# A change to a kernel

A Trainium2 kernel in raw Bass. Each change is traced through the code before it is run; then its result is given, and at the end why.

## The inputs

From the reference program:

~~~python
kernel_name = 'mk_cond_resid_d1_seqx_r4_2056f0'
_drawn_inputs = setup_inputs
def setup_inputs(seed: int=0):
    np.random.seed(seed)
    _w = jnp.asarray
    def _rec_inputs():
        import jax
        import jax.numpy as jnp
        _rk = jax.random.key(seed)
        x = -0.000125 + 0.9999 * jax.random.normal(jax.random.fold_in(_rk, 1), (32, 256, 256), jnp.float32)
        _lenS = 256 - jax.random.randint(jax.random.fold_in(_rk, 7), (32,), 0, max(1, 256 // 4) + 1, jnp.int32)
        _lenS2 = 256 - jax.random.randint(jax.random.fold_in(_rk, 8), (32,), 0, max(1, 256 // 4) + 1, jnp.int32)
        itok_B_0_15 = jax.random.randint(jax.random.fold_in(_rk, 11), (32,), 0, 16, jnp.int32)
        return (x, itok_B_0_15)
    x, itok_B_0_15 = _rec_inputs()
    def _L0_cond_setup():
        import jax, jax.numpy as jnp
        import numpy as np
        B, N, DIM = (32, 256, 256)
        HID = 1024
        PART = 64
        OUT = 256
        SHARED = OUT - PART
        E = 16
        key = jax.random.key(seed)
        ks = jax.random.split(key, 8)
        s = 0.02
        return {'x': jax.random.normal(ks[0], (B, N, DIM), dtype=jnp.float32), 'indices': jax.random.randint(ks[1], (B,), 0, E, dtype=jnp.int64), 'fc1_w': jax.random.normal(ks[2], (HID, DIM), dtype=jnp.float32) * s, 'fc1_b': jnp.zeros((HID,), dtype=jnp.float32), 'fc2_w': jax.random.normal(ks[3], (SHARED, HID), dtype=jnp.float32) * s, 'fc2_b': jnp.zeros((SHARED,), dtype=jnp.float32), 'experts_w': jax.random.normal(ks[4], (E, PART, HID), dtype=jnp.float32) * s, 'experts_b': jnp.zeros((E, PART), dtype=jnp.float32)}
    _L0_cond_all = _L0_cond_setup()
    _L0_cond_in = {k: v for k, v in _L0_cond_all.items() if k in ('fc1_w', 'fc1_b', 'fc2_w', 'fc2_b', 'experts_w', 'experts_b')}
    del _L0_cond_all
    return {'x': x, 'itok_B_0_15': itok_B_0_15, 'L0_cond_fc1_w': _L0_cond_in['fc1_w'], 'L0_cond_fc1_b': _L0_cond_in['fc1_b'], 'L0_cond_fc2_w': _L0_cond_in['fc2_w'], 'L0_cond_fc2_b': _L0_cond_in['fc2_b'], 'L0_cond_experts_w': _L0_cond_in['experts_w'], 'L0_cond_experts_b': _L0_cond_in['experts_b']}
def setup_inputs(seed=0):
    import zlib
    import numpy as np
    out = dict(_drawn_inputs(seed))
    spreads = {'L0_cond_fc1_b': (0.0, 0.1), 'L0_cond_fc2_b': (0.0, 0.1), 'L0_cond_experts_b': (0.0, 0.1)}
    factors = {}
    for name, (base, spread) in spreads.items():
        noise = np.random.default_rng([zlib.crc32(name.encode()), seed]).standard_normal(out[name].shape)
        drawn = base * np.exp(spread * noise) if base else spread * noise
        out[name] = jnp.asarray(drawn.astype(out[name].dtype))
    for name, factor in factors.items():
        out[name] = (out[name] * factor).astype(out[name].dtype)
    return out
~~~

## The kernel

This version passes the check below.

~~~python
from contextlib import ExitStack
import concourse.bass as bass
from concourse import mybir
FP32 = mybir.dt.float32
FP32R = mybir.dt.float32r
ALU = mybir.AluOpType
ACT = mybir.ActivationFunctionType
HI, LO = 0, 1
def cond_mlp_residual(nc, x, index, fc1_w, fc1_b, fc2_w, fc2_b, experts_w, experts_b, out):
    P = 128
    ROWS, SEQ, DIM = x.shape
    HID = fc1_w.shape[0]
    SHARED = fc2_w.shape[0]
    E, PART = experts_w.shape[0], experts_w.shape[1]
    OUT = SHARED + PART
    B = 2
    T = SEQ // P
    TILES = B * T
    TOK = TILES * P
    BLOCKS = ROWS // B
    D = DIM // P
    K = HID // P
    HALF = K // 2
    BANK = 512
    FC1_BANKS = 4
    x_blocks = x.rearrange("(n b) (p t) d -> n p b (t d)", b=B, t=T)
    out_blocks = out.rearrange("(n b) (p t) d -> n p b (t d)", b=B, t=T)
    ctx = ExitStack()
    with ctx:
        def sbuf(name, shape, dtype=FP32):
            return ctx.enter_context(nc.sbuf_tensor(name, shape, dtype))
        def psum(name, shape):
            return ctx.enter_context(nc.psum_tensor(name, shape, FP32))
        def sem(name):
            return ctx.enter_context(nc.semaphore(name))
        w1t = sbuf("w1t", [P, D, 2, HID], FP32R)
        w2t = sbuf("w2t", [P, 2, B, K, 2 * OUT], FP32R)
        xt = sbuf("xt", [P, 2, D, 2, TOK], FP32R)
        ht = sbuf("ht", [P, 2, 2, K, TOK], FP32R)
        gelu = sbuf("gelu", [P, 2, 2 * TOK])
        x_in = sbuf("x_in", [P, 2, B, T * DIM])
        resid = sbuf("resid", [P, 2, B, T * DIM])
        e_in = sbuf("e_in", [P, 2, HID])
        w2_in = sbuf("w2_in", [P, 2, HID])
        bias = sbuf("bias", [P, 2, B, OUT])
        ident = sbuf("ident", [P, P])
        b1_in = sbuf("b1_in", [K, P])
        b1 = sbuf("b1", [P, K])
        index_sb = sbuf("index_sb", [1, ROWS], mybir.dt.int32)
        w1_in = resid[:, :, :, :].rearrange("p a b (t d) -> p (a b t) d", d=DIM)
        fc1_ps = psum("fc1_ps", [P, FC1_BANKS, BANK])
        acc_ps = psum("acc_ps", [P, 2, BANK])
        tr_ps = psum("tr_ps", [P, 2, BANK])
        w1_loaded = [sem(f"w1_loaded{n}") for n in range(2)]
        w2_loaded = sem("w2_loaded")
        b1_loaded = sem("b1_loaded")
        b2_loaded = sem("b2_loaded")
        index_loaded = sem("index_loaded")
        x_loaded = [sem(f"x_loaded{n}") for n in range(2)]
        e_loaded = [sem(f"e_loaded{n}") for n in range(2)]
        be_loaded = [sem(f"be_loaded{n}") for n in range(2)]
        stored = [sem(f"stored{n}") for n in range(2)]
        ident_zeroed = sem("ident_zeroed")
        ident_ready = sem("ident_ready")
        tr_filled = sem("tr_filled")
        tr_hi = sem("tr_hi")
        tr_lo = sem("tr_lo")
        acc_filled = sem("acc_filled")
        acc_hi = sem("acc_hi")
        acc_drained = sem("acc_drained")
        fc1_filled = sem("fc1_filled")
        gelu_done = sem("gelu_done")
        h_hi = sem("h_hi")
        h_lo = sem("h_lo")
        w2_copied = sem("w2_copied")
        resid_ready = sem("resid_ready")
        cross_added = sem("cross_added")
        TR_W1 = {(0, 0): 0, (0, 1): 1, (1, 0): 4, (1, 1): 5}
        TR_X0, TR_E0, TR_X1, TR_FIRST = 2, 6, 8, 10
        ACC_FIRST = 1 + K // 2
        PAIRS = (BLOCKS - 4) // 2
        block = ctx.enter_context(nc.Block())
        @block.sync
        def _(sp):
            def expert_numbers(row):
                return [sp.value_load(index_sb[0:1, bass.ds(row + b, 1)], min_val=0, max_val=E - 1)
                        for b in range(B)]
            def load_experts(par, experts):
                for b, e in enumerate(experts):
                    sp.dma_start(e_in[b * PART:(b + 1) * PART, par, :],
                                 experts_w[bass.ds(e, 1), :, :].rearrange("o p h -> (o p) h"))\
                        .then_inc(e_loaded[par], 16)
                    sp.dma_start(bias[:, par, b, SHARED:OUT],
                                 experts_b[bass.ds(e, 1), :].to_broadcast([P, PART]))\
                        .then_inc(be_loaded[par], 16)
            def load_x(i, par):
                sp.dma_start(x_in[:, par, :, :], x_blocks[i]).then_inc(x_loaded[par], 16)
            def step(i, par, x_ahead=True, e_ahead=True):
                nxt = 1 - par
                if e_ahead:
                    experts = expert_numbers(B * (i + 2))
                    sp.wait_ge(tr_filled, TR_FIRST + 4 * i - 2)
                    load_experts(par, experts)
                if x_ahead:
                    sp.wait_ge(tr_filled, TR_FIRST + 4 * i)
                    sp.wait_ge(resid_ready, i + 2)
                    load_x(i + 3, nxt)
                for b in range(B):
                    sp.wait_ge(acc_drained, ACC_FIRST + TILES * i + T * (b + 1))
                    sp.dma_start(out_blocks[i][:, b, :], resid[:, par, b, :])\
                        .then_inc(stored[par], 16)
            w1_v = fc1_w.rearrange("(c p) d -> p c d", p=P)
            sp.dma_start(w1_in[:, 0:HALF, :], w1_v[:, 0:HALF, :]).then_inc(w1_loaded[0], 16)
            sp.dma_start(w1_in[:, HALF:K, :], w1_v[:, HALF:K, :]).then_inc(w1_loaded[1], 16)
            sp.dma_start(w2_in[:, 0, :], fc2_w[0:P, :]).then_inc(w2_loaded, 16)
            sp.dma_start(w2_in[0:SHARED - P, 1, :], fc2_w[P:SHARED, :]).then_inc(w2_loaded, 16)
            sp.wait_ge(index_loaded, 16)
            load_experts(0, expert_numbers(0))
            load_x(1, 1)
            load_experts(1, expert_numbers(B))
            sp.wait_ge(tr_filled, TR_X0 + 2)
            sp.wait_ge(resid_ready, 1)
            load_x(2, 0)
            step(0, 0)
            with sp.Fori(0, PAIRS) as m:
                step(2 * m + 1, 1)
                step(2 * m + 2, 0)
            step(BLOCKS - 3, 1, x_ahead=False)
            step(BLOCKS - 2, 0, x_ahead=False, e_ahead=False)
            step(BLOCKS - 1, 1, x_ahead=False, e_ahead=False)
            for par in range(2):
                sp.wait_ge(stored[par], 16 * B * BLOCKS // 2)
        @block.gpsimd
        def _(pool):
            def residual(i, par, use):
                pool.wait_ge(x_loaded[par], 16 * (use + 1))
                pool.wait_ge(be_loaded[par], 16 * B * (use + 1))
                pool.wait_ge(stored[par], 16 * B * use)
                nc.gpsimd.tensor_tensor(
                    resid[:, par, :, :].rearrange("p b (t d) -> p b t d", t=T),
                    x_in[:, par, :, :].rearrange("p b (t d) -> p b t d", t=T),
                    bias[:, par, :, :].unsqueeze(2).to_broadcast([P, B, T, OUT]),
                    ALU.add).then_inc(resid_ready, 1)
            nc.gpsimd.memset(ident[:, :], 0.0).then_inc(ident_zeroed, 1)
            pool.wait_ge(ident_zeroed, 1)
            nc.gpsimd.affine_select(out=ident[:, :], in_=ident[:, :], compare_op=ALU.not_equal,
                                    fill=1.0, base=0, pattern=[[-1, P]], channel_multiplier=1)\
                .then_inc(ident_ready, 1)
            pool.wait_ge(tr_filled, TR_W1[1, 1] + 1)
            pool.wait_ge(b2_loaded, 16 * 2 * B)
            residual(0, 0, 0)
            pool.wait_ge(acc_drained, ACC_FIRST)
            for par, b in ((0, 1), (1, 0), (1, 1)):
                for part in (HI, LO):
                    cols = slice(part * OUT, part * OUT + SHARED)
                    nc.gpsimd.tensor_copy(w2t[:, par, b, :, cols],
                                          w2t[:, 0, 0, :, cols].bitcast(FP32))\
                        .then_inc(w2_copied, 1)
            residual(1, 1, 0)
            with pool.Fori(0, PAIRS) as m:
                residual(2 * m + 2, 0, m + 1)
                residual(2 * m + 3, 1, m + 1)
            residual(BLOCKS - 2, 0, BLOCKS // 2 - 1)
            residual(BLOCKS - 1, 1, BLOCKS // 2 - 1)
        @block.scalar
        def _(act):
            def transposed_hi(dst, src, n):
                act.wait_ge(tr_filled, n + 1)
                nc.scalar.activation(dst, src, ACT.Copy).then_inc(tr_hi, 1)
            def experts_hi(par, n, half, bank):
                transposed_hi(
                    w2t[:, par, :, half * HALF:(half + 1) * HALF, SHARED:OUT],
                    tr_ps[:, bank, :].rearrange("p (k b c) -> p b k c", k=HALF, b=B), n)
            def x_hi(par, n, d, bank):
                transposed_hi(xt[:, par, d, HI, :], tr_ps[:, bank, :], n)
            def w1_hi(half, d):
                n = TR_W1[half, d]
                transposed_hi(w1t[:, d, HI, half * HALF * P:(half + 1) * HALF * P],
                              tr_ps[:, n % 2, :], n)
            def shared_hi(f):
                act.wait_ge(acc_filled, f + 1)
                k = 2 * (f - 1)
                nc.scalar.activation(
                    w2t[:, 0, 0, k:k + 2, 0:SHARED],
                    acc_ps[:, f % 2, :].rearrange("p (k c) -> p k c", k=2)[:, :, 0:SHARED],
                    ACT.Copy).then_inc(acc_hi, 1)
            def chunk(i, par, j):
                n = K * i + j
                r = j // 2
                act.wait_ge(fc1_filled, n + 1)
                if j % 2 == 0 and not (isinstance(i, int) and i == 0 and r < 2):
                    act.wait_ge(h_lo, HALF * i + r - 1)
                half = slice((j % 2) * TOK, (j % 2 + 1) * TOK)
                nc.scalar.activation(gelu[:, r % 2, half], fc1_ps[:, j % FC1_BANKS, :],
                                     ACT.Gelu, bias=b1[:, j:j + 1]).then_inc(gelu_done, 1)
                if j % 2 == 1:
                    act.wait_ge(gelu_done, n + 1)
                    nc.scalar.activation(
                        ht[:, par, HI, 2 * r:2 * r + 2, :].rearrange("p k t -> p (k t)"),
                        gelu[:, r % 2, :], ACT.Copy).then_inc(h_hi, 1)
            def step(i, par, x_ahead=True):
                first = TR_FIRST + 4 * i
                for j in range(K):
                    if j in (0, 2):
                        experts_hi(1 - par, first + j // 2, j // 2, j // 2)
                    if j in (4, 6) and x_ahead:
                        x_hi(par, first + j // 2, j // 2 - 2, j // 2 - 2)
                    chunk(i + 1, 1 - par, j)
            act.dma_start(index_sb[:, :], index.rearrange("(o n) -> o n", o=1))\
                .then_inc(index_loaded, 16)
            act.dma_start(x_in[:, 0, :, :], x_blocks[0]).then_inc(x_loaded[0], 16)
            act.dma_start(b1_in[:, :], fc1_b.rearrange("(k p) -> k p", p=P))\
                .then_inc(b1_loaded, 16)
            for par in range(2):
                for b in range(B):
                    act.dma_start(bias[:, par, b, 0:SHARED],
                                  fc2_b.rearrange("(o n) -> o n", o=1).to_broadcast([P, SHARED]))\
                        .then_inc(b2_loaded, 16)
            w1_hi(0, 0)
            w1_hi(0, 1)
            for d in range(D):
                x_hi(0, TR_X0 + d, d, d)
            act.wait_ge(acc_drained, 1)
            for j in range(K):
                if j == 1:
                    w1_hi(1, 0)
                    w1_hi(1, 1)
                if j in (3, 4, 5, 6):
                    shared_hi(j - 2)
                if j == 6:
                    experts_hi(0, TR_E0, 0, 0)
                if j == 7:
                    experts_hi(0, TR_E0 + 1, 1, 1)
                chunk(0, 0, j)
            for d in range(D):
                x_hi(1, TR_X1 + d, d, d)
            step(0, 0)
            with act.Fori(0, PAIRS) as m:
                step(2 * m + 1, 1)
                step(2 * m + 2, 0)
            step(BLOCKS - 3, 1)
            step(BLOCKS - 2, 0, x_ahead=False)
        @block.vector
        def _(dve):
            def transposed_lo(dst, src, hi, n):
                dve.wait_ge(tr_hi, n + 1)
                nc.vector.tensor_tensor(dst, src, hi.bitcast(FP32), ALU.subtract)\
                    .then_inc(tr_lo, 1)
            def experts_lo(par, n, half, bank):
                ks = slice(half * HALF, (half + 1) * HALF)
                transposed_lo(
                    w2t[:, par, :, ks, OUT + SHARED:2 * OUT],
                    tr_ps[:, bank, :].rearrange("p (k b c) -> p b k c", k=HALF, b=B),
                    w2t[:, par, :, ks, SHARED:OUT], n)
            def x_lo(par, n, d, bank):
                transposed_lo(xt[:, par, d, LO, :], tr_ps[:, bank, :], xt[:, par, d, HI, :], n)
            def w1_lo(half, d):
                n = TR_W1[half, d]
                cols = slice(half * HALF * P, (half + 1) * HALF * P)
                transposed_lo(w1t[:, d, LO, cols], tr_ps[:, n % 2, :], w1t[:, d, HI, cols], n)
            def shared_lo(f):
                dve.wait_ge(acc_hi, f)
                k = 2 * (f - 1)
                nc.vector.tensor_tensor(
                    w2t[:, 0, 0, k:k + 2, OUT:OUT + SHARED],
                    acc_ps[:, f % 2, :].rearrange("p (k c) -> p k c", k=2)[:, :, 0:SHARED],
                    w2t[:, 0, 0, k:k + 2, 0:SHARED].bitcast(FP32), ALU.subtract)\
                    .then_inc(acc_drained, 1)
            def pair_lo(i, par, r):
                dve.wait_ge(h_hi, HALF * i + r + 1)
                nc.vector.tensor_tensor(
                    ht[:, par, LO, 2 * r:2 * r + 2, :].rearrange("p k t -> p (k t)"),
                    gelu[:, r % 2, :],
                    ht[:, par, HI, 2 * r:2 * r + 2, :].rearrange("p k t -> p (k t)").bitcast(FP32),
                    ALU.subtract).then_inc(h_lo, 1)
            def tile_out(i, par, t):
                q = TILES * i + t
                bank = (ACC_FIRST + t) % 2
                dst = resid[:, par, t // T, (t % T) * DIM:(t % T + 1) * DIM]
                dve.wait_ge(acc_filled, ACC_FIRST + q + 1)
                if t == 0:
                    dve.wait_ge(resid_ready, i + 1)
                nc.vector.tensor_tensor(dst, acc_ps[:, bank, OUT:2 * OUT], dst, ALU.add)\
                    .then_inc(cross_added, 1)
                dve.wait_ge(cross_added, q + 1)
                nc.vector.tensor_tensor(dst, acc_ps[:, bank, 0:OUT], dst, ALU.add)\
                    .then_inc(acc_drained, 1)
            def step(i, par, x_ahead=True):
                first = TR_FIRST + 4 * i
                for j in range(K):
                    if j in (0, 2):
                        experts_lo(1 - par, first + j // 2, j // 2, j // 2)
                    if j in (4, 6) and x_ahead:
                        x_lo(par, first + j // 2, j // 2 - 2, j // 2 - 2)
                    if j % 2 == 1:
                        pair_lo(i + 1, 1 - par, j // 2)
                        tile_out(i, par, j // 2)
            w1_lo(0, 0)
            w1_lo(0, 1)
            for d in range(D):
                x_lo(0, TR_X0 + d, d, d)
            dve.wait_ge(acc_filled, 1)
            nc.vector.tensor_copy(b1[:, :], acc_ps[:, 0, 0:K]).then_inc(acc_drained, 1)
            for j in range(K):
                if j == 1:
                    w1_lo(1, 0)
                    w1_lo(1, 1)
                if j in (3, 4, 5, 6):
                    shared_lo(j - 2)
                if j == 6:
                    experts_lo(0, TR_E0, 0, 0)
                if j == 7:
                    experts_lo(0, TR_E0 + 1, 1, 1)
                if j % 2 == 1:
                    pair_lo(0, 0, j // 2)
            for d in range(D):
                x_lo(1, TR_X1 + d, d, d)
            step(0, 0)
            with dve.Fori(0, PAIRS) as m:
                step(2 * m + 1, 1)
                step(2 * m + 2, 0)
            step(BLOCKS - 3, 1)
            step(BLOCKS - 2, 0, x_ahead=False)
            for t in range(TILES):
                tile_out(BLOCKS - 1, 1, t)
        @block.tensor
        def _(pe):
            def transpose_bank(n, bank, pieces):
                if not (isinstance(n, int) and n < 2):
                    pe.wait_ge(tr_lo, n - 1)
                for c, piece in enumerate(pieces):
                    last = nc.tensor.transpose(tr_ps[:, bank, c * P:(c + 1) * P], piece,
                                               ident[:, :])
                last.then_inc(tr_filled, 1)
            def w1_bank(half, d):
                n = TR_W1[half, d]
                pe.wait_ge(w1_loaded[half], 16)
                transpose_bank(n, n % 2, [w1_in[:, c, d * P:(d + 1) * P]
                                          for c in range(half * HALF, (half + 1) * HALF)])
            def x_bank(par, use, n, d, bank):
                if d == 0:
                    pe.wait_ge(x_loaded[par], 16 * (use + 1))
                transpose_bank(n, bank, [
                    x_in[:, par, t // T, (t % T) * DIM + d * P:(t % T) * DIM + (d + 1) * P]
                    for t in range(TILES)])
            def experts_bank(par, use, n, half, bank):
                if half == 0:
                    pe.wait_ge(e_loaded[par], 16 * B * (use + 1))
                transpose_bank(n, bank, [e_in[:, par, k * P:(k + 1) * P]
                                         for k in range(half * HALF, (half + 1) * HALF)])
            def shared_bank(f):
                if f == 1:
                    pe.wait_ge(w2_loaded, 32)
                else:
                    pe.wait_ge(acc_drained, f - 1)
                for c in range(2):
                    k = 2 * (f - 1) + c
                    ks = slice(k * P, (k + 1) * P)
                    at = c * (BANK // 2)
                    nc.tensor.transpose(acc_ps[:, f % 2, at:at + P], w2_in[:, 0, ks], ident[:, :])
                    last = nc.tensor.transpose(acc_ps[:, f % 2, at + P:at + SHARED],
                                               w2_in[0:SHARED - P, 1, ks],
                                               ident[0:SHARED - P, 0:SHARED - P])
                last.then_inc(acc_filled, 1)
            def stage2_chunk(i, par, j):
                n = K * i + j
                if not (isinstance(i, int) and i == 0 and j < FC1_BANKS):
                    pe.wait_ge(gelu_done, n - FC1_BANKS + 1)
                js = slice(j * P, (j + 1) * P)
                terms = [(d, w, v) for d in range(D) for w, v in ((HI, HI), (HI, LO), (LO, HI))]
                for at, (d, w, v) in enumerate(terms):
                    last = nc.tensor.matmul(fc1_ps[:, j % FC1_BANKS, :], w1t[:, d, w, js],
                                            xt[:, par, d, v, :],
                                            start=(at == 0), stop=(at == len(terms) - 1))
                last.then_inc(fc1_filled, 1)
            def stage3_half(i, par, t, half):
                q = TILES * i + t
                bank = (ACC_FIRST + t) % 2
                if half == 0:
                    pe.wait_ge(acc_drained, ACC_FIRST + q - 1)
                if t == 0:
                    pe.wait_ge(h_lo, HALF * i + (half + 1) * HALF // 2)
                ts = slice(t * P, (t + 1) * P)
                for k in range(half * HALF, (half + 1) * HALF):
                    nc.tensor.matmul(acc_ps[:, bank, :], ht[:, par, HI, k, ts],
                                     w2t[:, par, t // T, k, :], start=(k == 0), stop=False)
                    last = nc.tensor.matmul(acc_ps[:, bank, OUT:2 * OUT], ht[:, par, LO, k, ts],
                                            w2t[:, par, t // T, k, 0:OUT],
                                            start=False, stop=(k == K - 1))
                if half == 1:
                    last.then_inc(acc_filled, 1)
            def step(i, par, e_use, x_use, x_ahead=True):
                first = TR_FIRST + 4 * i
                for j in range(K):
                    if j in (0, 2):
                        experts_bank(1 - par, e_use, first + j // 2, j // 2, j // 2)
                    if j in (4, 6) and x_ahead:
                        x_bank(par, x_use, first + j // 2, j // 2 - 2, j // 2 - 2)
                    if j == 0:
                        pe.wait_ge(tr_lo, first)
                    stage2_chunk(i + 1, 1 - par, j)
                    stage3_half(i, par, j // 2, j % 2)
            pe.wait_ge(ident_ready, 1)
            pe.wait_ge(b1_loaded, 16)
            nc.tensor.transpose(acc_ps[:, 0, 0:K], b1_in[:, :], ident[0:K, 0:K])\
                .then_inc(acc_filled, 1)
            w1_bank(0, 0)
            w1_bank(0, 1)
            for d in range(D):
                x_bank(0, 0, TR_X0 + d, d, d)
            pe.wait_ge(tr_lo, TR_X0 + D)
            for j in range(K):
                if j == 1:
                    w1_bank(1, 0)
                    w1_bank(1, 1)
                if j in (3, 4, 5, 6):
                    shared_bank(j - 2)
                if j == 4:
                    pe.wait_ge(tr_lo, TR_W1[1, 1] + 1)
                if j in (6, 7):
                    experts_bank(0, 0, TR_E0 + j - 6, j - 6, j - 6)
                stage2_chunk(0, 0, j)
            for d in range(D):
                x_bank(1, 0, TR_X1 + d, d, d)
            pe.wait_ge(w2_copied, 6)
            step(0, 0, 0, 1)
            with pe.Fori(0, PAIRS) as m:
                step(2 * m + 1, 1, m + 1, m + 1)
                step(2 * m + 2, 0, m + 1, m + 2)
            step(BLOCKS - 3, 1, BLOCKS // 2 - 1, BLOCKS // 2 - 1)
            step(BLOCKS - 2, 0, BLOCKS // 2 - 1, 0, x_ahead=False)
            for t in range(TILES):
                for half in range(2):
                    stage3_half(BLOCKS - 1, 1, t, half)
_INS = ["x", "itok_B_0_15", "L0_cond_fc1_w", "L0_cond_fc1_b", "L0_cond_fc2_w", "L0_cond_fc2_b",
        "L0_cond_experts_w", "L0_cond_experts_b"]
def kernel(**inputs):
    import numpy as np
    import concourse.bacc as bacc
    from concourse.bass_utils import run_bass_kernel_spmd
    nc = bacc.Bacc("TRN2", target_bir_lowering=False, num_devices=1)
    arrays, args = {}, []
    for name in _INS:
        a = np.ascontiguousarray(inputs[name])
        arrays[f"in_{name}"] = a
        args.append(nc.dram_tensor(f"in_{name}", a.shape, mybir.dt.from_np(a.dtype),
                                   kind="ExternalInput").ap())
    out = nc.dram_tensor("out", arrays["in_x"].shape, FP32, kind="ExternalOutput").ap()
    cond_mlp_residual(nc, *args, out)
    r = run_bass_kernel_spmd(nc, [arrays], core_ids=[0])
    return r.results[0]["out"]
~~~

## The check

Each version is built for the chip and then run in the instruction-level simulator with its race detector on. The run must end, and the outputs must be finite and agree with the reference within bounds. A version can fail by a data race, a semaphore race, a deadlock, NaN or inf, wrong values, a read of memory that it has not written, or a refusal by the build. The simulator fills memory that was never written with NaN and refuses most reads of bytes that still belong to an earlier tile. The race detector takes semaphore waits and drains, with what follows from them, as order. Queue order serves between TensorE's matmuls and transposes, except in the row-tile case below; on another engine it does not order a compute instruction's write after an earlier compute instruction's read, whatever the distance. It also counts as data races, when nothing orders them, two engines on one PSUM bank and 32-partition quadrant, reads included; two matmuls from different row tiles of one tiling mode into one bank and quadrant; and two Pool instructions in which different Q7 cores both read or both write the same 16 partitions, the cores being counted from each operand's start partition. A wait on an engine's compute instruction covers its earlier compute instructions. Most reads of SBUF or PSUM bytes last written under another tensor's name are refused, padding included.

## Change 1, to the kernel above

~~~diff
--- before.py
+++ after.py
@@ -23,6 +23,7 @@
     HALF = K // 2
     BANK = 512
     FC1_BANKS = 4
+    WARM = 8
     x_blocks = x.rearrange("(n b) (p t) d -> n p b (t d)", b=B, t=T)
     out_blocks = out.rearrange("(n b) (p t) d -> n p b (t d)", b=B, t=T)
     ctx = ExitStack()
@@ -66,17 +67,19 @@
         tr_hi = sem("tr_hi")
         tr_lo = sem("tr_lo")
         acc_filled = sem("acc_filled")
-        acc_hi = sem("acc_hi")
+        shared_hi = sem("shared_hi")
         acc_drained = sem("acc_drained")
         fc1_filled = sem("fc1_filled")
         gelu_done = sem("gelu_done")
         h_hi = sem("h_hi")
         h_lo = sem("h_lo")
-        w2_copied = sem("w2_copied")
+        row_copied = sem("row_copied")
+        odd_copied = sem("odd_copied")
+        gelu_loaded = sem("gelu_loaded")
         resid_ready = sem("resid_ready")
         cross_added = sem("cross_added")
-        TR_W1 = {(0, 0): 0, (0, 1): 1, (1, 0): 4, (1, 1): 5}
-        TR_X0, TR_E0, TR_X1, TR_FIRST = 2, 6, 8, 10
+        TR_X0, TR_X1, TR_E0, TR_FIRST = 0, 6, 8, 10
+        TR_W1 = {(0, 0): 2, (0, 1): 3, (1, 0): 4, (1, 1): 5}
         ACC_FIRST = 1 + K // 2
         PAIRS = (BLOCKS - 4) // 2
         block = ctx.enter_context(nc.Block())
@@ -110,14 +113,20 @@
                     sp.dma_start(out_blocks[i][:, b, :], resid[:, par, b, :])\
                         .then_inc(stored[par], 16)
             w1_v = fc1_w.rearrange("(c p) d -> p c d", p=P)
+            sp.dma_start(x_in[:, 0, :, :], x_blocks[0]).then_inc(x_loaded[0], 16)
             sp.dma_start(w1_in[:, 0:HALF, :], w1_v[:, 0:HALF, :]).then_inc(w1_loaded[0], 16)
             sp.dma_start(w1_in[:, HALF:K, :], w1_v[:, HALF:K, :]).then_inc(w1_loaded[1], 16)
             sp.dma_start(w2_in[:, 0, :], fc2_w[0:P, :]).then_inc(w2_loaded, 16)
             sp.dma_start(w2_in[0:SHARED - P, 1, :], fc2_w[P:SHARED, :]).then_inc(w2_loaded, 16)
             sp.wait_ge(index_loaded, 16)
+            load_x(1, 1)
             load_experts(0, expert_numbers(0))
-            load_x(1, 1)
             load_experts(1, expert_numbers(B))
+            sp.wait_ge(acc_drained, ACC_FIRST)
+            for b in range(B):
+                for cols in (slice(0, SHARED), slice(OUT, OUT + SHARED)):
+                    sp.dma_start(w2t[:, 1, b, :, cols], w2t[:, 0, 0, :, cols])\
+                        .then_inc(odd_copied, 16)
             sp.wait_ge(tr_filled, TR_X0 + 2)
             sp.wait_ge(resid_ready, 1)
             load_x(2, 0)
@@ -149,13 +158,6 @@
             pool.wait_ge(tr_filled, TR_W1[1, 1] + 1)
             pool.wait_ge(b2_loaded, 16 * 2 * B)
             residual(0, 0, 0)
-            pool.wait_ge(acc_drained, ACC_FIRST)
-            for par, b in ((0, 1), (1, 0), (1, 1)):
-                for part in (HI, LO):
-                    cols = slice(part * OUT, part * OUT + SHARED)
-                    nc.gpsimd.tensor_copy(w2t[:, par, b, :, cols],
-                                          w2t[:, 0, 0, :, cols].bitcast(FP32))\
-                        .then_inc(w2_copied, 1)
             residual(1, 1, 0)
             with pool.Fori(0, PAIRS) as m:
                 residual(2 * m + 2, 0, m + 1)
@@ -177,13 +179,6 @@
                 n = TR_W1[half, d]
                 transposed_hi(w1t[:, d, HI, half * HALF * P:(half + 1) * HALF * P],
                               tr_ps[:, n % 2, :], n)
-            def shared_hi(f):
-                act.wait_ge(acc_filled, f + 1)
-                k = 2 * (f - 1)
-                nc.scalar.activation(
-                    w2t[:, 0, 0, k:k + 2, 0:SHARED],
-                    acc_ps[:, f % 2, :].rearrange("p (k c) -> p k c", k=2)[:, :, 0:SHARED],
-                    ACT.Copy).then_inc(acc_hi, 1)
             def chunk(i, par, j):
                 n = K * i + j
                 r = j // 2
@@ -206,34 +201,32 @@
                     if j in (4, 6) and x_ahead:
                         x_hi(par, first + j // 2, j // 2 - 2, j // 2 - 2)
                     chunk(i + 1, 1 - par, j)
+            act.dma_start(b1_in[:, :], fc1_b.rearrange("(k p) -> k p", p=P))\
+                .then_inc(b1_loaded, 16)
             act.dma_start(index_sb[:, :], index.rearrange("(o n) -> o n", o=1))\
                 .then_inc(index_loaded, 16)
-            act.dma_start(x_in[:, 0, :, :], x_blocks[0]).then_inc(x_loaded[0], 16)
-            act.dma_start(b1_in[:, :], fc1_b.rearrange("(k p) -> k p", p=P))\
-                .then_inc(b1_loaded, 16)
             for par in range(2):
                 for b in range(B):
                     act.dma_start(bias[:, par, b, 0:SHARED],
                                   fc2_b.rearrange("(o n) -> o n", o=1).to_broadcast([P, SHARED]))\
                         .then_inc(b2_loaded, 16)
+            act.wait_ge(ident_ready, 1)
+            nc.scalar.activation(gelu[:, 0, 0:1], ident[:, 0:1], ACT.Gelu).then_inc(gelu_loaded, 1)
+            act.wait_ge(gelu_loaded, 1)
+            for d in range(D):
+                x_hi(0, TR_X0 + d, d, d)
             w1_hi(0, 0)
             w1_hi(0, 1)
-            for d in range(D):
-                x_hi(0, TR_X0 + d, d, d)
+            w1_hi(1, 0)
             act.wait_ge(acc_drained, 1)
             for j in range(K):
                 if j == 1:
-                    w1_hi(1, 0)
                     w1_hi(1, 1)
-                if j in (3, 4, 5, 6):
-                    shared_hi(j - 2)
-                if j == 6:
-                    experts_hi(0, TR_E0, 0, 0)
-                if j == 7:
-                    experts_hi(0, TR_E0 + 1, 1, 1)
+                if j in (6, 7):
+                    x_hi(1, TR_X1 + j - 6, j - 6, j - 6)
                 chunk(0, 0, j)
-            for d in range(D):
-                x_hi(1, TR_X1 + d, d, d)
+            for half in range(2):
+                experts_hi(0, TR_E0 + half, half, half)
             step(0, 0)
             with act.Fori(0, PAIRS) as m:
                 step(2 * m + 1, 1)
@@ -258,14 +251,15 @@
                 n = TR_W1[half, d]
                 cols = slice(half * HALF * P, (half + 1) * HALF * P)
                 transposed_lo(w1t[:, d, LO, cols], tr_ps[:, n % 2, :], w1t[:, d, HI, cols], n)
-            def shared_lo(f):
-                dve.wait_ge(acc_hi, f)
+            def shared_split(f):
                 k = 2 * (f - 1)
-                nc.vector.tensor_tensor(
-                    w2t[:, 0, 0, k:k + 2, OUT:OUT + SHARED],
-                    acc_ps[:, f % 2, :].rearrange("p (k c) -> p k c", k=2)[:, :, 0:SHARED],
-                    w2t[:, 0, 0, k:k + 2, 0:SHARED].bitcast(FP32), ALU.subtract)\
-                    .then_inc(acc_drained, 1)
+                src = acc_ps[:, f % 2, :].rearrange("p (k c) -> p k c", k=2)[:, :, 0:SHARED]
+                hi = w2t[:, 0, 0, k:k + 2, 0:SHARED]
+                dve.wait_ge(acc_filled, f + 1)
+                nc.vector.tensor_copy(hi, src).then_inc(shared_hi, 1)
+                dve.wait_ge(shared_hi, f)
+                nc.vector.tensor_tensor(w2t[:, 0, 0, k:k + 2, OUT:OUT + SHARED], src,
+                                        hi.bitcast(FP32), ALU.subtract).then_inc(acc_drained, 1)
             def pair_lo(i, par, r):
                 dve.wait_ge(h_hi, HALF * i + r + 1)
                 nc.vector.tensor_tensor(
@@ -295,26 +289,28 @@
                     if j % 2 == 1:
                         pair_lo(i + 1, 1 - par, j // 2)
                         tile_out(i, par, j // 2)
+            dve.wait_ge(acc_filled, 1)
+            nc.vector.tensor_copy(b1[:, :], acc_ps[:, 0, 0:K]).then_inc(acc_drained, 1)
+            for d in range(D):
+                x_lo(0, TR_X0 + d, d, d)
             w1_lo(0, 0)
             w1_lo(0, 1)
-            for d in range(D):
-                x_lo(0, TR_X0 + d, d, d)
-            dve.wait_ge(acc_filled, 1)
-            nc.vector.tensor_copy(b1[:, :], acc_ps[:, 0, 0:K]).then_inc(acc_drained, 1)
+            w1_lo(1, 0)
             for j in range(K):
                 if j == 1:
-                    w1_lo(1, 0)
                     w1_lo(1, 1)
+                if j in (6, 7):
+                    x_lo(1, TR_X1 + j - 6, j - 6, j - 6)
                 if j in (3, 4, 5, 6):
-                    shared_lo(j - 2)
-                if j == 6:
-                    experts_lo(0, TR_E0, 0, 0)
-                if j == 7:
-                    experts_lo(0, TR_E0 + 1, 1, 1)
+                    shared_split(j - 2)
                 if j % 2 == 1:
                     pair_lo(0, 0, j // 2)
-            for d in range(D):
-                x_lo(1, TR_X1 + d, d, d)
+            for half in range(2):
+                experts_lo(0, TR_E0 + half, half, half)
+            dve.wait_ge(acc_drained, ACC_FIRST)
+            for cols in (slice(0, SHARED), slice(OUT, OUT + SHARED)):
+                nc.vector.tensor_copy(w2t[:, 0, 1, :, cols], w2t[:, 0, 0, :, cols].bitcast(FP32))\
+                    .then_inc(row_copied, 1)
             step(0, 0)
             with dve.Fori(0, PAIRS) as m:
                 step(2 * m + 1, 1)
@@ -397,41 +393,49 @@
                     if j in (4, 6) and x_ahead:
                         x_bank(par, x_use, first + j // 2, j // 2 - 2, j // 2 - 2)
                     if j == 0:
-                        pe.wait_ge(tr_lo, first)
+                        pe.wait_ge(tr_lo, TR_X1 + D if isinstance(i, int) and i == 0 else first)
                     stage2_chunk(i + 1, 1 - par, j)
+                    if isinstance(i, int) and i == 0 and j == 0:
+                        pe.wait_ge(tr_lo, TR_E0 + 2)
+                    if isinstance(i, int) and i == 0 and j == 2 * T:
+                        pe.wait_ge(row_copied, 2)
                     stage3_half(i, par, j // 2, j % 2)
             pe.wait_ge(ident_ready, 1)
+            for _ in range(WARM):
+                nc.tensor.matmul(fc1_ps[:, FC1_BANKS - 1, 0:P], ident[:, :], ident[:, :],
+                                 start=True, stop=True)
             pe.wait_ge(b1_loaded, 16)
             nc.tensor.transpose(acc_ps[:, 0, 0:K], b1_in[:, :], ident[0:K, 0:K])\
                 .then_inc(acc_filled, 1)
+            for d in range(D):
+                x_bank(0, 0, TR_X0 + d, d, d)
             w1_bank(0, 0)
             w1_bank(0, 1)
-            for d in range(D):
-                x_bank(0, 0, TR_X0 + d, d, d)
-            pe.wait_ge(tr_lo, TR_X0 + D)
+            w1_bank(1, 0)
+            pe.wait_ge(tr_lo, TR_W1[0, 1] + 1)
             for j in range(K):
                 if j == 1:
-                    w1_bank(1, 0)
                     w1_bank(1, 1)
                 if j in (3, 4, 5, 6):
                     shared_bank(j - 2)
                 if j == 4:
                     pe.wait_ge(tr_lo, TR_W1[1, 1] + 1)
                 if j in (6, 7):
-                    experts_bank(0, 0, TR_E0 + j - 6, j - 6, j - 6)
+                    x_bank(1, 0, TR_X1 + j - 6, j - 6, j - 6)
                 stage2_chunk(0, 0, j)
-            for d in range(D):
-                x_bank(1, 0, TR_X1 + d, d, d)
-            pe.wait_ge(w2_copied, 6)
+            for half in range(2):
+                experts_bank(0, 0, TR_E0 + half, half, half)
             step(0, 0, 0, 1)
+            pe.wait_ge(odd_copied, 16 * 2 * B)
             with pe.Fori(0, PAIRS) as m:
                 step(2 * m + 1, 1, m + 1, m + 1)
                 step(2 * m + 2, 0, m + 1, m + 2)
             step(BLOCKS - 3, 1, BLOCKS // 2 - 1, BLOCKS // 2 - 1)
             step(BLOCKS - 2, 0, BLOCKS // 2 - 1, 0, x_ahead=False)
-            for t in range(TILES):
+            for t in range(0, TILES, 2):
                 for half in range(2):
-                    stage3_half(BLOCKS - 1, 1, t, half)
+                    for u in range(2):
+                        stage3_half(BLOCKS - 1, 1, t + u, half)
 _INS = ["x", "itok_B_0_15", "L0_cond_fc1_w", "L0_cond_fc1_b", "L0_cond_fc2_w", "L0_cond_fc2_b",
         "L0_cond_experts_w", "L0_cond_experts_b"]
 def kernel(**inputs):
~~~

### Trace

1. The diff, hunk by hunk.
 - `WARM = 8`: a count for warm-up matmuls.
 - Semaphores: `acc_hi` becomes `shared_hi`, `w2_copied` becomes `row_copied` and `odd_copied`, and `gelu_loaded` is new. The transpose numbers become X0 = 0,1; W1 = 2..5; X1 = 6,7; E0 = 8,9.
 - sync: block 0 of x is loaded here first, `load_x(1, 1)` moves up, and four SBUF-to-SBUF DMAs copy `w2t[:, 0, 0]` into `w2t[:, 1, b]`.
 - gpsimd: the six `w2t` copies and their `acc_drained` wait go.
 - scalar: `shared_hi(f)` goes, DMAs are reordered, a one-column Gelu preload is added, and the prologue is reordered.
 - vector: `shared_split` writes both halves, the b1 copy comes first, and two `tensor_copy` into `w2t[:, 0, 1]` are added.
 - tensor: warm matmuls into `fc1_ps` bank 3, a reordered prologue, new waits in `step(0)`, and an interleaved tail.
 Sizes: K = 8, HALF = 4, TILES = 4, BLOCKS = 16, ACC_FIRST = 5, PAIRS = 6.

2. Transpose numbering. PE issues 0,1 (x), 2,3,4 (w1), 5 at j=1, 6,7 at j=6,7, then 8,9. ACT and DVE list the same order, so `tr_filled`, `tr_hi` and `tr_lo` count the same events. Bank n%2 is reused after `pe.wait_ge(tr_lo, n - 1)`: n=2 waits for 1 and n=9 waits for 8. Stage 2 of block 0 waits `tr_lo` 4 (x 0,1 and w1 2,3), then 6 at j=4. Closed.

3. Does `resid`, which `w1_in` aliases, get written too early? Pool waits `tr_filled` at `TR_W1[1, 1] + 1` = 6, which follows all four w1 banks. `load_x(2, 0)` waits `tr_filled` 2, after transposes 0 and 1, and `resid_ready` 1. Both readers of `x_in[:, 0]` are covered.

4. Warm matmuls. They write 128 columns of `fc1_ps` bank 3 from `ident`, after `pe.wait_ge(ident_ready, 1)`. The next writer, `stage2_chunk(0, 0, 3)`, is also TensorE with the same row tile, and its first matmul has start=True. ACT reads the bank only after `fc1_filled`. Closed.

5. Gelu preload. It reads `ident[:, 0:1]` after `ident_ready` and writes `gelu[:, 0, 0:1]`. `act.wait_ge(gelu_loaded, 1)` precedes the chunk that overwrites it. Closed.

6. The acc banks in the prologue. The b1 transpose goes to bank 0 and DVE drains it (`acc_drained` 1). f=1 uses untouched bank 1; f=2 waits `acc_drained` 1; f=3 waits 2; f=4 waits 3. `shared_split` waits `acc_filled` f+1, writes `hi`, waits `shared_hi` f, and subtracts. The removed ACT reads take no remaining waits with them, and `acc_drained` ends at 5.

7. Prologue deadlock. At j=6 DVE does `x_lo(6)` before `shared_split(4)`. PE issues `shared_bank(4)` (waits `acc_drained` 3, given at DVE j=4) and then `x_bank` 6 (waits `tr_lo` 5). x block 1 is loaded by `load_x(1, 1)`, issued before SP waits `acc_drained` 5. ACT at j=4 and j=6 needs `h_lo` 1 and 2, given by DVE at j=1 and j=3. No cycle.

8. PE reads of `w2t[:, 0]` in `step(0)`. Stage 3 t=0 waits only `acc_drained` 4, but before it `pe.wait_ge(tr_lo, TR_E0 + 2)` = 10 comes from `experts_lo`, issued on DVE after all four splits, and that wait covers DVE's earlier instructions. The ACT hi parts are covered since DVE waited `tr_hi`. Row 1 is first read at t=2, j=4, where `row_copied` 2 is awaited. Both DVE row copies read FP32 bitcasts and write FP32R after `dve.wait_ge(acc_drained, ACC_FIRST)`. Closed.

9. The new operand on SP. The lines are `sp.dma_start(w2t[:, 1, b, :, cols], w2t[:, 0, 0, :, cols])` after `sp.wait_ge(acc_drained, ACC_FIRST)`. Timing first: `acc_drained` 5 follows both halves of every split, the destination columns 0:192 and 256:448 are disjoint from the expert columns, and PE waits `odd_copied` 64 = 4 × 16 before block 1. The partitions are dim 0 and the runs are 192 × 4 = 768 bytes. The order is sound.
 Is the operand type legal for this queue? `w2t = sbuf("w2t", [P, 2, B, K, 2 * OUT], FP32R)`, so both sides are float32r, and neither side is bitcast. The Trainium skill's DMA page says that a float32r source is read as float32, so a float32r destination always casts, and that a cast during DMA belongs to the GpSimd queue (SWDGE) only, enforced at build time. SP is HWDGE. Equal declared types therefore do not help: this is float32 to float32r, a cast, issued from SP.
 Is there a counterexample among the other SP or ACT DMAs? Their SBUF destinations are `x_in`, `w1_in` (a view of `resid`), `w2_in`, `e_in`, `bias` and `b1_in`, all FP32 by default, and `index_sb`, int32. Their stores read FP32 `resid`. So none of them has a float32r destination; these four DMAs are the only ones. The removed Pool copies were engine instructions with an FP32 bitcast source, not DMAs. The suspicion stands: the build refuses the kernel at the first of the four.

10. Steady loop. `pe.wait_ge(odd_copied, 16 * 2 * B)` stands before `Fori`. In a middle trip, m=3, the steps are i=7 and 8, with `first` = 38 and 42; the changed conditions hold only for an int i equal to 0, so the wait is `tr_lo` `first` as before. `first` at i=1 is 14 = 10 + 4, consistent with four transposes per step.

11. The tail. The order is t=0 half 0, t=1 half 0, t=0 half 1, t=1 half 1, then t=2, 3. With q=60 and 61 the waits are `acc_drained` 64 and 65; 65 means tile 59 is drained, which does not depend on tile 60. For q=62, 66 means tile 60 is drained, and its fill was signalled at its half 1. The two tiles of a pair sit in different banks, so each start flag clears only its own bank. `h_lo` 62 is awaited at t=0 half 0 and 64 at t=0 half 1, ahead of t=1's same halves. `acc_filled` still rises in tile order. Closed.

12. Weighing. The semaphore counts, banks and reordering all hold. One fault remains: four SP-issued DMAs write a float32r destination, which counts as a cast and is reserved to the GpSimd queue. It is met when the kernel is built, ahead of any run-time effect and on every schedule. The forecast is a refusal by the build.

Verdict before the run: the build refuses it (chance of passing: 4 in 100).

### Result

The version was refused by the build.

~~~text
ValueError: only gpsimd can initiate dmas that cast (dtypes that differ, or float32r to float32r), but attempted to cast in_=AP(tensor=SBTensorHandle(name='w2t', shape=VecI64([128, 2, 2, 8, 512]), dtype=dt.float32r, base_partition=0, manual_sbuf_range=None, manual_base_name=None, donated_from=None), offset=0, ap=[[16384, 128], [512, 8], [1, 192]], const_val=None, runtime_checks=(), dep_tracking_offset=None) to out=AP(tensor=SBTensorHandle(name='w2t', shape=VecI64([128, 2, 2, 8, 512]), dtype=dt.float32r, base_partition=0, manual_sbuf_range=None, manual_base_name=None, donated_from=None), offset=8192, ap=[[16384, 128], [512, 8], [1, 192]], const_val=None, runtime_checks=(), dep_tracking_offset=None)
  line 453, in kernel: cond_mlp_residual(nc, *args, out)
  line 86, in cond_mlp_residual: @block.sync
  line 128, in _: sp.dma_start(w2t[:, 1, b, :, cols], w2t[:, 0, 0, :, cols])\
~~~

## Trying a fix

Step 9 found this fault: the message's float32r-to-float32r copy of `w2t` is the first `odd_copied` DMA, destination offset 8192; GpSimd must issue all four. Separately, `TR_E0 = 8` makes `step(0, 0)` reload `e_in[:, 0]` at `tr_filled` 8, before transposes 8 and 9 read it.

~~~diff
--- before.py
+++ after.py
@@ -103,5 +103,6 @@
                 if e_ahead:
                     experts = expert_numbers(B * (i + 2))
-                    sp.wait_ge(tr_filled, TR_FIRST + 4 * i - 2)
+                    sp.wait_ge(tr_filled, TR_E0 + 2 if isinstance(i, int) and i == 0
+                               else TR_FIRST + 4 * i - 2)
                     load_experts(par, experts)
                 if x_ahead:
@@ -123,9 +124,4 @@
             load_experts(0, expert_numbers(0))
             load_experts(1, expert_numbers(B))
-            sp.wait_ge(acc_drained, ACC_FIRST)
-            for b in range(B):
-                for cols in (slice(0, SHARED), slice(OUT, OUT + SHARED)):
-                    sp.dma_start(w2t[:, 1, b, :, cols], w2t[:, 0, 0, :, cols])\
-                        .then_inc(odd_copied, 16)
             sp.wait_ge(tr_filled, TR_X0 + 2)
             sp.wait_ge(resid_ready, 1)
@@ -159,4 +155,9 @@
             pool.wait_ge(b2_loaded, 16 * 2 * B)
             residual(0, 0, 0)
+            pool.wait_ge(acc_drained, ACC_FIRST)
+            for b in range(B):
+                for cols in (slice(0, SHARED), slice(OUT, OUT + SHARED)):
+                    pool.dma_start(w2t[:, 1, b, :, cols], w2t[:, 0, 0, :, cols])\
+                        .then_inc(odd_copied, 16)
             residual(1, 1, 0)
             with pool.Fori(0, PAIRS) as m:
~~~

GpSimd may issue casting DMAs, and its `acc_drained` 5 wait covers every source write. The four increments still total 64 for PE. `step(0, 0)` on SP now waits for `tr_filled` 10, so both E0 transposes have read `e_in[:, 0]`; PE reaches 10 without that reload, so no cycle arises. Later steps keep their counts. The remaining risk is how the build and simulator treat a float32r cast within SBUF; a pass is likely. Chance of passing: 86 in 100.

The patched version passed the check.

The run confirms that the GpSimd-issued copies build and that the whole program passes, in the simulator and not on a chip. The patch cures the refusal. No run tested the `tr_filled` hunk alone. "GpSimd must issue all four" is too strong: by the message's rule, SP could issue them with both operands bitcast to FP32. The price is that Pool again waits for `acc_drained` before `residual(1, 1, 0)`.

## Why change 1 failed

The deciding rule comes from the builder's message, and the Trainium skill's DMA page agrees: a DMA into a float32r destination is a cast whatever the source's declared type, and only GpSimd may issue it. The builder stops there, before any race is examined. The earlier `nc.gpsimd.tensor_copy` calls were engine instructions, so the rule did not touch them.

For the wait in SP's step the rule is that a reload needs a count past the last transpose that reads the buffer. The old numbering, with `TR_E0` at 6, gave that.

On a chip. The build refuses this version, so no program exists and nothing reaches a chip.

The trace in hindsight. The forecast was right, and step 9 decided it.

Step 12 is false in "The semaphore counts, banks and reordering all hold. One fault remains". At i = 0 the SP wait `TR_FIRST + 4 * i - 2` no longer covers the renumbered expert transposes, so `load_experts(par, experts)` could overwrite `e_in[:, 0]` before PE has finished reading it. No step tested this wait. The race was not run, since the build stopped first.

The refusal settles the operand doubt of step 9. The patched version passed with both places mended, so the race rests on the code and not on a run of its own.

To carry over. When a copy moves from an engine instruction to a DMA, check the declared dtype of both operands against the issuing queue: float32r to float32r counts as a cast. When transpose numbers are reordered, recompute each unchanged wait whose constant assumed the old order.
